# A change to a kernel

A Trainium2 kernel in raw Bass. Each change is traced through the code before it is run; then its result is given, and at the end why.

## The inputs

From the reference program:

~~~python
kernel_name = 'mk_vit_tower_d1_tok_img256_r4_4c53b4'
~~~

The reference program's inputs, by name, type and shape:

~~~text
x: float32 [4, 64, 128, 64]
L0_tok_W: float32 [64, 1152]
L0_attn_dt: float32 [64, 16]
L0_attn_B_w: float32 [16, 64]
L0_attn_C_w: float32 [64, 16]
L0_attn_conv_w: float32 [64, 1, 4]
L0_attn_conv_b: float32 [64]
L0_attn_in_w: float32 [128, 64]
L0_attn_in_b: float32 [128]
L0_attn_out_w: float32 [64, 64]
L0_attn_out_b: float32 [64]
L0_attn_gamma: float32 [64]
L0_attn_beta: float32 [64]
L0_ffn_ln1_w: float32 [64]
L0_ffn_ln2_w: float32 [64]
L0_ffn_wq: float32 [64, 64]
L0_ffn_wk: float32 [32, 64]
L0_ffn_wv: float32 [32, 64]
L0_ffn_wo: float32 [64, 64]
L0_ffn_router_w: float32 [8, 64]
L0_ffn_w1: float32 [8, 170, 64]
L0_ffn_w2: float32 [8, 64, 170]
L0_ffn_w3: float32 [8, 170, 64]
~~~

## The kernel

This version passes the check below. Parts that the changes do not touch are left out, as marked.

~~~python
from contextlib import ExitStack
import numpy as np
import concourse.bass as bass
from concourse import mybir
ALU = mybir.AluOpType
ACT = mybir.ActivationFunctionType
AX = mybir.AxisListType
F32 = mybir.dt.float32
F32R = mybir.dt.float32r
BF16 = mybir.dt.bfloat16
P = 128
BATCH, CHAN, TIME, VARS = 4, 64, 128, 64
PATCH, STRIDE = 16, 8
NPATCH = TIME // STRIDE
TOK = VARS * NPATCH
PAIRS = BATCH // 2
HALF = TOK // 2
NM = NPATCH // 2
NFREQ = PATCH // 2 + 1
STATE = 16
TAPS = 4
HEADS, KV, HD = 4, 2, 16
SBLK = TOK // P
# ... lines 24 to 27 left out
CHUNKS = BATCH * 2
NEG = -1e30
PARAMS = [("in_x", 128), ("in_r", 128), ("ssm_dt", 32), ("ssm_B", 32), ("ssm_C", 128), ("out_w", 128),
          ("wq", 128), ("wq_rot", 128), ("wk", 64), ("wk_rot", 64), ("wv", 32), ("wo", 64), ("router", 16),
# ... lines 32 to 38 stand in the diff
        out[name] = (at, width)
        at += width
    return out, at
# ... lines 42 to 63 stand in the diff
            return ctx.enter_context(nc.sbuf_tensor(name, shape, dt))
        def sem(name):
            return ctx.enter_context(nc.semaphore(name))
        ps = ctx.enter_context(nc.psum_tensor("ps", [P, 8, HALF], F32))
        XSLOT = (NM + 1) * STRIDE * VARS
        early = sb("early", [P, 3 * XSLOT])
        work = sb("work", [P, 12 * TOK + 4])
        params = sb("params", [P, NPARAM])
        masks = sb("masks", [P, 3, P], BF16)
        spec = sb("spec", [P, 3, STRIDE, CHAN])
        H = sb("H", [P, PAIRS, TOK])
        mix = sb("mix", [P, PAIRS, TOK])
        high = sb("high", [P, PAIRS, TOK], F32R)
        low = sb("low", [P, PAIRS, TOK], F32R)
        khigh = sb("khigh", [P, TOK], F32R)
        klow = sb("klow", [P, TOK], F32R)
# ... lines 80 to 86 stand in the diff
            return params[rows, a:a + w]
        def tile(i):
            return work[:, i * TOK:(i + 1) * TOK]
        def cut(t, c):
            return t[:, HALF * c:HALF * (c + 1)]
        xs = [early[:, XSLOT * i:XSLOT * (i + 1)].rearrange("p (m r v) -> p m r v", r=STRIDE, v=VARS) for i in range(3)]
        normed = early[:, 0:2 * TOK].rearrange("p (a t) -> p a t", a=PAIRS)
# ... lines 94 to 100 left out
        dA, cprod, csum, zeros, z, y = tile(5), tile(6), tile(7), tile(8), tile(9), tile(10)
        xpad = work[:, 11 * TOK:12 * TOK + TAPS - 1]
        tokW = work[0:2 * NFREQ, 3 * TOK:7 * TOK].rearrange("k (o c) -> k o c", o=CHAN)
        dft = work[0:2 * NFREQ, 7 * TOK:7 * TOK + PATCH]
# ... lines 105 to 107 left out
        hr = [tile(6), tile(7)]
        prod_cos, prod_sin = tile(8), tile(9)
        cos_t, sin_t = tile(10), tile(11)
# ... lines 111 to 123 left out
        kt_flat = KT[:].rearrange("p i h t -> p (i h t)")
        qt_flat = QT[:].rearrange("p i g t -> p (i g t)")
        NW = EPAIRS * HTILES * P
        w1_high, w1_low, w3_high = kt_flat[:, 0:NW], kt_flat[:, NW:2 * NW], qt_flat[:, 0:NW]
        w3_low = [khigh[:, 0:NW // 2], klow[:, 0:NW // 2]]
        toks = [kt_flat[:, 3 * TOK:4 * TOK], low[:, 1, :], kt_flat[:, 4 * TOK:5 * TOK], kt_flat[:, 5 * TOK:6 * TOK]]
        part_high = [high[:, 0, :], high[:, 1, :]]
# ... lines 131 to 138 stand in the diff
        patches_ready = sem("patches_ready"); h_ready = sem("h_ready")
        centered = sem("centered"); sq_ready = sem("sq_ready"); var_ready = sem("var_ready")
        rstd_ready = sem("rstd_ready"); hn_ready = sem("hn_ready"); xp_ready = sem("xp_ready")
        res_ready = sem("res_ready"); sres_ready = sem("sres_ready"); xconv_ready = sem("xconv_ready")
        ssm_ready = sem("ssm_ready"); dA_ready = sem("dA_ready"); y_ready = sem("y_ready")
        cy_ready = sem("cy_ready"); g_ready = sem("g_ready"); outw_ready = sem("outw_ready"); o_ready = sem("o_ready")
        tot_ready = sem("tot_ready"); bnmean_ready = sem("bnmean_ready"); negmean_ready = sem("negmean_ready")
        sqs_ready = sem("sqs_ready"); vtot_ready = sem("vtot_ready"); bnvar_ready = sem("bnvar_ready")
        bnrstd_ready = sem("bnrstd_ready"); h2_ready = sem("h2_ready")
        centered2 = sem("centered2"); sq2_ready = sem("sq2_ready"); var2_ready = sem("var2_ready")
        s2_ready = sem("s2_ready"); ms_ready = sem("ms_ready"); r_ready = sem("r_ready"); hr_ready = sem("hr_ready")
        rot_ready = sem("rot_ready"); rot_taken = sem("rot_taken"); rot_sum = sem("rot_sum")
# ... lines 151 to 158 stand in the diff
        wo_ready = sem("wo_ready"); x1_ready = sem("x1_ready"); sq3_ready = sem("sq3_ready")
        var3_ready = sem("var3_ready"); inv3_ready = sem("inv3_ready"); flat_ready = sem("flat_ready")
        high3 = sem("high3"); split3 = sem("split3"); base_ready = sem("base_ready")
        tok_in = [sem(f"tok_in{b}") for b in range(BATCH)]
        logit_ready = sem("logit_ready"); rdiff = sem("rdiff"); rexp = sem("rexp"); rw_ready = sem("rw_ready")
        wT_ready = sem("wT_ready"); wT_out = sem("wT_out"); w_stored = sem("w_stored")
        moe_w_in = sem("moe_w_in"); w2_in = sem("w2_in"); w_high = sem("w_high"); w_split = sem("w_split")
        gates_in = [[sem(f"gates_in{b}{q}") for q in range(EPAIRS)] for b in range(BATCH)]
        h1_ready = sem("h1_ready"); h3_ready = sem("h3_ready"); silu_ready = sem("silu_ready"); hid_ready = sem("hid_ready")
        hid_used = sem("hid_used"); y2_ready = sem("y2_ready"); gy_ready = sem("gy_ready"); acc_step = sem("acc_step")
        fin_ready = sem("fin_ready"); fin_out = sem("fin_out")
# ... lines 170 to 182 stand in the diff
        side_order = beats(0, (0, 1)) + tail(0) + beats(1, (2,)) + beats(1, (3,)) + tail(1)
# ... lines 184 to 191 stand in the diff
        for i in range(NSA, len(side_order)):
            name, _, c = side_order[i]
            for e, n in enumerate(moe_when[name + str(c)]):
                moe_at[e].setdefault(n, []).append(i)
        side_bank, side_before, last_on = [], [], {}
        for i, (name, _, c) in enumerate(side_order):
            if name == "pick":
                side_bank.append(None)
                side_before.append(None)
                continue
            bank = (len(side_bank) % 3) if i < NSA else 7 if name == "turn" else 6 + c
            side_before.append(last_on.get(bank))
# ... lines 204 to 210 stand in the diff
        def stack_queries(queue, b):
            p, buf, h0 = b // 2, b % 2, CHAN * (b % 2)
            for grp, part in enumerate((high, high, low)):
                for g in range(KV):
                    src = h0 + 32 * g
                    queue.dma_start(QT[32 * grp:32 * grp + 32, buf, g, :].bitcast(F32),
                                    part[src:src + 32, p, :].bitcast(F32)).then_inc(queries_in[b], 16)
        @block.sync
        def _(sp):
# ... lines 220 to 228 left out
            sp.dma_start(masks[:], masks_d.rearrange("m p s -> p m s")).then_inc(masks_in, 16)
            sp.wait_ge(patches_ready, 1)
            load_x(3)
            sp.wait_ge(cy_ready, UNITS)
            sp.dma_start(cos_t, rope_d[0]).then_inc(rope_in, 16)
# ... lines 234 to 240 stand in the diff
                    sp.wait_ge(logits_t, NB * (b - 1))
                for grp, part in enumerate((khigh, klow, khigh)):
                    for h in range(HEADS):
                        src = 64 * p + 32 * (b % 2) + HD * (h // 2)
# ... lines 245 to 268 stand in the diff
                    rows = slice(CHAN * (b % 2), CHAN * (b % 2) + CHAN)
                    sp.dma_start(toks[b][0:CHAN].bitcast(F32), part_high[p][rows].bitcast(F32)).then_inc(tok_in[b], 16)
                    sp.dma_start(toks[b][CHAN:P].bitcast(F32), part_low[p][rows].bitcast(F32)).then_inc(tok_in[b], 16)
                sp.wait_ge(wT_out, p + 1)
                for j in range(SBLK):
                    sp.dma_start(w_dram[:, 2 * TOK * p:2 * TOK * (p + 1)].rearrange(
                        "e (b j s) -> j b e s", b=2, j=SBLK)[j], wT[16 * j:16 * (j + 1)]).then_inc(w_stored, 16)
# ... lines 276 to 288 left out
        def _(pool):
            done = [0]
            def settle(ins):
                done[0] += 1
                ins.then_inc(pool_step, 1)
                pool.wait_ge(pool_step, done[0])
            pool.memset(spec[:], 0.0).then_inc(spec_blank, 1)
# ... lines 296 to 320 stand in the diff
            def parts_and_base(p):
                for c in range(2):
# ... lines 323 to 326 left out
                    pool.tensor_tensor(h, h, cut(mix[:, p, :], c), ALU.add).then_inc(base_ready, 1)
# ... lines 328 to 353 left out
        def _(act):
            done = [0]
            def settle(ins):
                done[0] += 1
                ins.then_inc(act_step, 1)
                act.wait_ge(act_step, done[0])
# ... lines 360 to 364 left out
            def patches_out(b):
                act.wait_ge(patches_ready, b + 1)
                dst = H[CHAN * (b % 2):CHAN * (b % 2 + 1), b // 2, :].rearrange("c (v m two) -> c two m v", m=NM, two=2)
# ... lines 368 to 414 left out
            for u in range(UNITS):
                m = cut(ms[u // 2], u % 2)
                act.wait_ge(ms_ready, u + 1)
                settle(act.activation(m, m, ACT.Ln, bias=par("eps6")))
                act.activation(m, m, ACT.Exp, scale=-0.5).then_inc(r_ready, 1)
# ... lines 420 to 431 stand in the diff
                p = b // 2
                act.activation(V[:, b, :, :, 0:HD].rearrange("p j g d -> p (j g) d"),
                               ps[:, 4 + b % 2, 2 * P * p:2 * P * (p + 1)].rearrange("p (n d) -> p n d", d=HD),
                               ACT.Copy).then_inc(v_placed, 1)
            for i in range(4):
# ... lines 437 to 443 stand in the diff
                place_values(b)
            def side(i):
                name, a, c = side_order[i]
                bank = side_bank[i]
                if name == "den":
                    n = den_index(a, c)
                    act.wait_ge(den_ready, n + 1)
                    if n >= 2:
                        act.wait_ge(attn_ready, n - 1)
                    settle(act.activation(cut(rden, n % 2), ps[:, bank, :], ACT.Ln))
                    act.activation(cut(rden, n % 2), cut(rden, n % 2), ACT.Exp, scale=-1.0).then_inc(rden_ready, 1)
                elif name == "var":
                    act.wait_ge(var3_ready, 2 * a + c + 1)
                    settle(act.activation(cut(inv3, c), ps[:, bank, :], ACT.Ln, bias=par("eps6")))
                    act.activation(cut(inv3, c), cut(inv3, c), ACT.Exp, scale=-0.5).then_inc(inv3_ready, 1)
                elif name == "pick" and c == 0:
                    act.wait_ge(rdiff, a + 1)
                    act.activation(rt[1], rt[1], ACT.Exp).then_inc(rexp, 1)
                elif name == "turn":
                    act.wait_ge(wT_ready, a + 1)
                    if a:
# ... lines 465 to 471 stand in the diff
                    w = HALF * (half + 1) - max(HALF * half, P * j)
                    G = NG * b + gi
                    if G >= 4:
                        act.wait_ge(pv_done, G - 3)
                    for g in range(KV):
                        n = 2 * G + g
                        bank = 3 + 2 * (n % 2)
                        act.wait_ge(logits_t, n + 1)
                        act.activation(PT[:, G % 4, 2 * g:2 * g + 2, 0:w], ps[:, bank:bank + 2, 0:w], ACT.Exp,
                                       scale=float(HD) ** -0.5).then_inc(probs_ready, 1)
# ... lines 482 to 491 stand in the diff
                    act.wait_ge(stored[k % 2], 16 * (k // 2))
                act.activation(final[:, k % 2], ps[:, 6, 0:256].rearrange("p (b o) -> p b o", b=4),
                               ACT.Copy).then_inc(fin_out, 1)
# ... lines 495 to 515 left out
        def _(dve):
            done = [0]
            def settle(ins):
                done[0] += 1
                ins.then_inc(dve_step, 1)
                dve.wait_ge(dve_step, done[0])
            dve.wait_ge(spec_blank, 1)
            dve.wait_ge(weff_ready, 1)
            lo, hi = slice(0, CHAN), slice(CHAN, P)
            src = ps[:, 7, :].rearrange("p (o r) -> p r o", r=PATCH)
# ... lines 526 to 551 left out
            def mixer_scan(p):
                rows = slice(32 * p, 32 * p + 32)
                for c in range(2):
                    h, first = HALF * c, 1 if c == 0 else 0
# ... lines 556 to 595 left out
            for u in range(UNITS):
                m = cut(ms[u // 2], u % 2)
                dve.wait_ge(s2_ready, u + 1)
                dve.tensor_tensor(m, m, ps[:, 4 + u, :], ALU.mult).then_inc(ms_ready, 1)
                settle(dve.tensor_tensor(cut(normed[:, u // 2, :], u % 2), ps[:, u, :], cut(inv2[u // 2], u % 2), ALU.mult))
            for u in range(UNITS):
                dve.wait_ge(r_ready, u + 1)
# ... lines 603 to 625 stand in the diff
                    if i >= 2:
                        dve.wait_ge(rot_split, i - 1)
                    rotate(i)
                if i:
# ... lines 630 to 653 stand in the diff
            def side(i):
                name, p, c = side_order[i]
                bank = side_bank[i]
# ... lines 657 to 663 stand in the diff
                elif name == "wo":
                    x1 = cut(mix[:, p, :], c)
                    dve.wait_ge(wo_ready, 2 * p + c + 1)
                    dve.tensor_tensor(x1, ps[:, bank, :], cut(normed[:, p, :], c), ALU.add).then_inc(x1_ready, 1)
# ... lines 668 to 702 left out
                elif name == "pick" and c == 3:
                    settle(dve.tensor_tensor(rt[5], rt[5], ident8, ALU.mult))
                    settle(dve.tensor_reduce(r_min, rt[5], AX.X, ALU.min))
                    settle(dve.tensor_tensor(rt[2], ident8, bcast(r_min), ALU.is_equal))
                elif name == "pick":
                    settle(dve.tensor_tensor(rt[3], rt[3], rt[2], ALU.add))
                    settle(dve.scalar_tensor_tensor(r_den, r_m, 1e-9, r_m2, ALU.add, ALU.add))
# ... lines 710 to 727 stand in the diff
                dve.wait_ge(y2_ready, m + 1)
                if k % 2 == 0:
                    dve.wait_ge(gates_in[b][q], 32)
                if m >= 2:
                    kk, qq = divmod(m - 2, EPAIRS)
# ... lines 733 to 749 left out
        def _(pe):
            pe.wait_ge(tokw_in, 32)
            for o in range(CHAN // 2):
                mm = pe.matmul(ps[:, 7, PATCH * o:PATCH * (o + 1)],
                               tokW[:, 2 * o:2 * o + 2, :].rearrange("k o c -> k (o c)"), dft, start=True, stop=True)
            mm.then_inc(weff_ready, 1)
            def patches(b, steps=range(STRIDE)):
# ... lines 757 to 759 left out
                for r in steps:
                    first, last = r == 0, r == STRIDE - 1
                    pe.matmul(ps[0:CHAN, b, :], spec[:, 0, r, :], xb[:, 0:NM, r, :], start=first, stop=last)
                    pe.matmul(ps[CHAN:P, b, :], spec[:, 1, r, :], xb[:, 0:NM, r, :], start=first, stop=False)
                    mm = pe.matmul(ps[CHAN:P, b, :], spec[:, 2, r, :], xb[:, 1:NM + 1, r, :], start=False, stop=last)
                if last:
                    mm.then_inc(patches_ready, 1)
            def one(bank, lhsT, rhs, rows=slice(0, P)):
                return pe.matmul(ps[rows, bank, :], lhsT, rhs, start=True, stop=True)
# ... lines 769 to 813 left out
            pe.matmul(ps[:, 5, 0:1], par("bn_mean"), vtot, start=True, stop=True).then_inc(bnvar_ready, 1)
            for u in range(UNITS):
                pe.wait_ge(h2_ready, u + 1)
                one(u, par("center"), cut(H[:, u // 2, :], u % 2)).then_inc(centered2, 1)
            for u in range(UNITS):
                pe.wait_ge(sq2_ready, u + 1)
# ... lines 820 to 826 stand in the diff
                        for j in range(4):
                            t0 = HALF * (u % 2) + P * j
# ... lines 829 to 863 stand in the diff
                    pe.wait_ge(queries_in[b], 16 * 3 * KV)
                tb, s0, ns, h0, nh = units[i]
                for n in range(nh):
                    h = HEAD_ORDER[h0 + n]
                    at = n * ns * P
                    diag = s0 + ns == tb + 1
                    kt = KT[0:96, b % 2, h, P * s0:P * (s0 + ns)]
                    mm = pe.matmul(ps[:, bank, at:at + ns * P], QT[0:96, b % 2, h // 2, P * tb:P * (tb + 1)], kt,
                                   start=True, stop=not diag)
                    if diag:
                        mm = pe.matmul(ps[:, bank, at + (ns - 1) * P:at + ns * P], ident_b, mask_ts, start=False, stop=True)
                mm.then_inc(scores_ready, 1)
            def prob_unit(b, gi, g):
                half, j = groups[gi]
                n = 2 * (NG * b + gi) + g
                bank = 3 + 2 * (n % 2)
# ... lines 880 to 891 stand in the diff
            def pv_group(G):
                b, gi = divmod(G, NG)
                half, j = groups[gi]
# ... lines 895 to 907 stand in the diff
                    pe.wait_ge(rden_ready, den_index(p, c) + 1)
                elif name == "wo":
# ... lines 910 to 914 left out
                elif name == "turn":
                    pe.wait_ge(wT_out, p + 1)
            def side(i):
                name, p, c = side_order[i]
                bank = side_bank[i]
                if name == "pick":
# ... lines 921 to 927 stand in the diff
                        n = den_index(2 * p + half, c)
                        pe.wait_ge(attn_ready, n + 1)
                        mm = one(bank, par("wo"), attn_n[:, n % 4, :], slice(CHAN * half, CHAN * (half + 1)))
                    mm.then_inc(wo_ready, 1)
                elif name == "var":
                    pe.wait_ge(sq3_ready, 2 * p + c + 1)
                    one(bank, par("chan_mean"), cut(sq3, c)).then_inc(var3_ready, 1)
                elif name == "route":
                    pe.wait_ge(flat_ready, 2 * p + 2)
                    for j in range(SBLK):
                        mm = pe.matmul(ps[:, bank, 16 * j:16 * (j + 1)], flat[:, P * j:P * (j + 1)], par("router"),
                                       start=True, stop=True)
                    mm.then_inc(logit_ready, 1)
# ... lines 941 to 959 stand in the diff
                    if G:
                        pv_group(G - 1)
# ... lines 962 to 967 stand in the diff
                m, i = divmod(n, HTILES)
                k, q = divmod(m, EPAIRS)
# ... lines 970 to 1001 left out
            def finish(k):
# ... lines 1003 to 1009 left out
                for blk in range(4):
                    t0 = HALF * (k % 2) + P * blk
                    pe.matmul(ps[:, 6, CHAN * blk:CHAN * (blk + 1)], H[:, b // 2, t0:t0 + P], par("pick%d" % (b % 2)),
                              start=(blk == 0), stop=False, skip_group_check=True)
                for blk in range(4):
                    mm = pe.matmul(ps[:, 6, CHAN * blk:CHAN * (blk + 1)], acc[:, k % 2, P * blk:P * (blk + 1)],
# ... lines 1016 to 1034 left out
def _constants():
# ... lines 1036 to 1038 left out
    dft = np.concatenate([np.cos(ang), -np.sin(ang)], 0) / np.sqrt(PATCH)
# ... lines 1040 to 1042 left out
    sign = np.where(np.arange(HD) < HD // 2, -1.0, 1.0)[:, None]
    rope = np.stack([np.tile(np.cos(emb).T, (P // HD, 1)), np.tile(sign * np.sin(emb).T, (P // HD, 1))])
    i = np.arange(P)
    masks = np.stack([np.eye(P), np.where(i[None, :] > i[:, None], NEG, 0.0), np.where(i[None, :] < i[:, None], NEG, 0.0)])
    eye64 = np.eye(CHAN)
    chan_mean = _pair_diag(np.full((CHAN, CHAN), 1.0 / CHAN))
# ... lines 1049 to 1055 stand in the diff
            "eps5": np.full((P, 1), 1e-5), "eps6": np.full((P, 1), 1e-6)}
def kernel(**inputs):
    import ml_dtypes
# ... lines 1059 to 1065 left out
    def put(name, value):
        at, w = cols[name]
# ... lines 1068 to 1071 left out
    half = HD // 2
# ... lines 1073 to 1081 left out
    wq, wk = a["L0_ffn_wq"], a["L0_ffn_wk"]
# ... lines 1083 to 1088 left out
    for h in range(HEADS):
        wo[32 * h:32 * h + HD] = a["L0_ffn_wo"][:, HD * h:HD * (h + 1)].T
    put("wo", wo)
    put("router", _pair_diag(a["L0_ffn_router_w"].T))
    put("conv_w", twice(a["L0_attn_conv_w"]))
    for name, v in (("conv_b", a["L0_attn_conv_b"]), ("in_b_x", in_b[:CHAN]), ("in_b_r", in_b[CHAN:]),
# ... lines 1095 to 1101 stand in the diff
        for e in range(EXPERTS):
            t[:, e // 2, HID * (e % 2):HID * (e % 2 + 1)] = w[e].T
        return t.reshape(CHAN, -1)
    w2 = a["L0_ffn_w2"]
    w2t = np.zeros((P, EPAIRS, 4, CHAN), np.float32)
    for q in range(EPAIRS):
        even, odd = w2[2 * q].T, w2[2 * q + 1].T
        cut = P - REST
# ... lines 1110 to 1120 left out
    for name, v in arrays.items():
        v = np.ascontiguousarray(v)
        feed[f"in_{name}"] = v
        args.append(nc.dram_tensor(f"in_{name}", v.shape, _mybir.dt.from_np(v.dtype), kind="ExternalInput").ap())
    args.append(nc.dram_tensor("out_0", (BATCH, TOK, CHAN), F32, kind="ExternalOutput").ap())
# ... lines 1126 to 1128 left out
~~~

## The check

Each version is built for the chip and then run in the instruction-level simulator with its race detector on. The run must end, and the outputs must be finite and agree with the reference within bounds. A version can fail by a data race, a semaphore race, a deadlock, NaN or inf, wrong values, a read of memory that it has not written, or a refusal by the build. The simulator fills memory that was never written with NaN and refuses most reads of bytes that still belong to an earlier tile.

## Change 1, to the kernel above

~~~diff
--- before.py
+++ after.py
@@ -32,7 +32,7 @@
           ("conv_w", 4), ("conv_b", 1), ("in_b_x", 1), ("in_b_r", 1), ("out_b", 1), ("gamma", 1), ("beta", 1),
           ("ln1", 1), ("ln2", 1),
           ("center", 128), ("chan_mean", 128), ("bn_mean", 128), ("den_sel", 128), ("ident", 128),
-          ("ident2", 64), ("pick0", 64), ("pick1", 64), ("expert_id", 8), ("eps5", 1), ("eps6", 1)]
+          ("ident2", 64), ("pick0", 64), ("pick1", 64), ("expert_id", 8), ("eps5", 1), ("eps6", 1), ("head_rows", 4)]
 def param_columns():
     at, out = 0, {}
     for name, width in PARAMS:
@@ -42,22 +42,26 @@
 HEAD_ORDER = [0, 2, 1, 3]
 def max_units():
     units = []
-    for tb in range(SBLK):
-        first = min(tb + 1, 4)
-        for h in range(0, HEADS, 4 // first if first < 3 else 1):
-            units.append((tb, 0, first, h, 4 // first if first < 3 else 1))
-    for tb in range(4, SBLK):
-        n = tb - 3
-        for h in range(0, HEADS, 4 // n if n < 3 else 1):
-            units.append((tb, 4, n, h, 4 // n if n < 3 else 1))
+    for tb, s0 in [(tb, 0) for tb in range(SBLK)] + [(tb, 4) for tb in range(4, SBLK)]:
+        n = min(tb + 1 - s0, 4)
+        heads = 4 // n if n < 3 else 1
+        for h in range(0, HEADS, heads):
+            units.append((tb, s0, n, h, heads))
     return units
+def max_slots(units):
+    first = sum(u[0] < 4 for u in units)
+    slots = [("unit", i) for i in range(len(units))]
+    slots.insert(first + 2, ("turn", 0))
+    return first, slots + [("turn", 1)]
 def prob_groups():
-    return [(1, j) for j in range(SBLK)] + [(0, j) for j in range(SBLK // 2)]
+    return [(0, j) for j in range(SBLK // 2)] + [(1, j) for j in range(SBLK)]
 def vit_tower(nc, x, tok_W, params_d, dft_d, rope_d, masks_d, w1_d, w3_d, w2_d, out):
     cols, NPARAM = param_columns()
     units, groups = max_units(), prob_groups()
     NU, NG = len(units), len(groups)
-    SLOTS = NU + 1
+    FIRST, slot_list = max_slots(units)
+    SLOTS = len(slot_list)
+    ready_at = slot_list.index(("turn", 0)) + 1
     UNITS = 2 * PAIRS
     with ExitStack() as ctx:
         def sb(name, shape, dt=F32):
@@ -80,7 +84,7 @@
         QT = sb("QT", [P, 2, KV, TOK], F32R)
         KT = sb("KT", [P, 2, HEADS, TOK], F32R)
         small = sb("small", [P, 72])
-        negmax = sb("negmax", [32, 2, P], F32R)
+        negmax = sb("negmax", [P, 2, 4, HEADS, 2], F32R)
         w_dram = nc.dram_tensor("routing_weights", [EXPERTS, BATCH * TOK], F32, kind="Internal").ap()
         def par(name, rows=slice(0, P)):
             a, w = cols[name]
@@ -131,8 +135,8 @@
         part_low = [low[:, 0, :], kt_flat[:, 6 * TOK:7 * TOK]]
         sums, sqs, tot, vtot = small[:, 0:4], small[:, 4:6], small[:, 6:7], small[:, 7:8]
         negmean, bnscale = small[:, 8:9], small[:, 9:10]
-        maxima = small[:, 16:48].rearrange("p (h b) -> p h b", h=HEADS)
-        maxima_far = small[:, 48:64].rearrange("p (h b) -> p h b", h=HEADS)
+        maxima = small[:, 16:48].rearrange("p (c j h) -> p c h j", c=2, j=4)
+        maxima_far = small[:, 48:64].rearrange("p (j h) -> p h j", j=4)
         params_in = sem("params_in"); tokw_in = sem("tokw_in"); rope_in = sem("rope_in"); masks_in = sem("masks_in")
         x_in = [sem(f"x_in{b}") for b in range(BATCH)]
         weff_ready = sem("weff_ready"); weff_placed = sem("weff_placed"); spec_blank = sem("spec_blank")
@@ -151,8 +155,8 @@
         rot_high = sem("rot_high"); rot_split = sem("rot_split")
         v_ready = sem("v_ready"); v_placed = sem("v_placed"); v_blank = sem("v_blank"); kt_blank = sem("kt_blank")
         pads_blank = sem("pads_blank")
-        keys_in = [sem(f"keys_in{i}") for i in range(2)]; queries_in = [sem(f"queries_in{b}") for b in range(BATCH)]; m_in = [sem(f"m_in{i}") for i in range(2)]
-        scores_ready = sem("scores_ready"); maxed = sem("maxed"); maxima_ready = sem("maxima_ready")
+        keys_in = [sem(f"keys_in{i}") for i in range(2)]; queries_in = [sem(f"queries_in{b}") for b in range(BATCH)]; maxima_placed = sem("maxima_placed")
+        scores_ready = sem("scores_ready"); maxed = sem("maxed");
         max_turned = sem("max_turned"); negmax_ready = sem("negmax_ready")
         logits_t = sem("logits_t"); probs_ready = sem("probs_ready"); pv_done = sem("pv_done"); o_out = sem("o_out")
         den_ready = sem("den_ready"); rden_ready = sem("rden_ready"); attn_ready = sem("attn_ready")
@@ -170,13 +174,21 @@
         stored = [sem(f"stored{i}") for i in range(2)]
         dve_step = sem("dve_step"); act_step = sem("act_step"); pool_step = sem("pool_step")
         block = ctx.enter_context(nc.Block())
-        rot_items = [(kind, p, c) for p in range(PAIRS) for kind in "qk" for c in range(2)]
+        rot_items = [("q", 0, 0), ("q", 0, 1), ("k", 0, 0), ("k", 0, 1), ("q", 1, 0), ("q", 1, 1)]
         NB = 2 * NG
-        A_FROM, A_TO = 8, 23
-        def a_until(k):
-            return min(SLOTS, max(0, -(-SLOTS * (k + 1 - A_FROM) // (A_TO - A_FROM))))
+        NHALF = NB // 3
+        AHEAD = 27
+        def slots_until(b, k):
+            if k < NHALF:
+                start, left = (ready_at, SLOTS - ready_at) if b == 0 else (AHEAD, SLOTS - AHEAD)
+                return SLOTS * b + start + min(left, -(-left * (k + 1) // (NHALF - 1)))
+            if b == BATCH - 1:
+                return SLOTS * BATCH
+            return SLOTS * (b + 1) + -(-AHEAD * (k + 1 - NHALF) // (NB - NHALF))
+        def slot_bank(b, i):
+            return (SLOTS * b + i) % 3
         def beats(p, batches_den):
-            return [("den", b, c) for b in batches_den for c in (1, 0)]
+            return [("den", b, c) for b in batches_den for c in range(2)]
         def tail(p):
             return ([("wo", p, c) for c in range(2)] + [("var", p, c) for c in range(2)]
                     + [("route", p, 0)] + [("pick", p, i) for i in range(5)] + [("turn", p, 0)])
@@ -184,8 +196,8 @@
         NSA = 7 + 11
         attn_at = {}
         for i in range(NSA):
-            attn_at.setdefault((3, 1 + (22 * i) // NSA), []).append(i)
-        moe_when = {"den0": (2, 3, 4), "wo0": (5, 5, 6), "wo1": (7, 7, 8), "var0": (10, 11, 12), "var1": (10, 11, 13),
+            attn_at.setdefault((BATCH - 1, NHALF + (i * (NB - NHALF)) // NSA), []).append(i)
+        moe_when = {"den1": (2, 3, 4), "wo0": (5, 5, 6), "wo1": (7, 7, 8), "var0": (10, 11, 12), "var1": (10, 11, 13),
                     "route0": (15, 15, 16), "pick0": (17, 17, 18), "pick1": (19, 19, 20), "pick2": (21, 21, 22),
                     "pick3": (23, 23, 24), "pick4": (25, 25, 26), "turn0": (28, 29, 29)}
         moe_at = [{}, {}, {}]
@@ -204,7 +216,7 @@
             side_bank.append(bank)
             last_on[bank] = i
         def den_index(b, c):
-            return 2 * b + 1 - c
+            return 2 * b + c
         def used_after(t):
             m, i = divmod(t, HTILES)
             return 2 * m + 1 + i
@@ -234,7 +246,7 @@
             sp.dma_start(sin_t, rope_d[1]).then_inc(rope_in, 16)
             def stack_keys(b):
                 p, buf = b // 2, b % 2
-                sp.wait_ge(rot_split, 4 * (p + 1))
+                sp.wait_ge(rot_split, 4)
                 if b == 0:
                     sp.wait_ge(kt_blank, 1)
                 if b >= 2:
@@ -245,24 +257,16 @@
                         dst = 32 * grp + HD * (h % 2)
                         sp.dma_start(KT[dst:dst + HD, buf, h, :].bitcast(F32),
                                      part[src:src + HD, :].bitcast(F32)).then_inc(keys_in[buf], 16)
-            def place_maxima(b):
-                sp.wait_ge(negmax_ready, 2 * (b + 1))
-                for part in range(2):
-                    for a in range(2):
-                        at = 96 + 2 * a + part
-                        sp.dma_start(QT[at:at + 1, b % 2, :, :].bitcast(F32).rearrange("p g (j s) -> p (g j) s", s=P),
-                                     negmax[16 * a:16 * (a + 1), part, :].bitcast(F32)).then_inc(m_in[b % 2], 16)
             stack_keys(0)
             stack_keys(1)
-            place_maxima(0)
+            sp.wait_ge(v_ready, 2)
+            sp.wait_ge(rot_split, len(rot_items))
             for rows in (slice(0, CHAN), slice(CHAN, P)):
                 sp.dma_start(w1_raw[rows], w1_d).then_inc(moe_w_in, 16)
                 sp.dma_start(w3_raw[rows], w3_d).then_inc(moe_w_in, 16)
             sp.dma_start(w2.rearrange("p q s o -> p (q s o)"), w2_d).then_inc(w2_in, 16)
-            place_maxima(1)
             for b in (2, 3):
                 stack_keys(b)
-                place_maxima(b)
             for p in range(PAIRS):
                 sp.wait_ge(split3, 2 * (p + 1))
                 for b in (2 * p, 2 * p + 1):
@@ -296,25 +300,24 @@
             pool.memset(xpad[:, 0:TAPS - 1], 0.0).then_inc(pads_blank, 1)
             pool.wait_ge(weff_ready, 1)
             pool.memset(zeros, 0.0).then_inc(pads_blank, 1)
+            pool.wait_ge(pads_blank, 2)
             settle(pool.memset(kt_flat.bitcast(F32), 0.0))
+            pool.wait_ge(params_in, 16)
             for h in range(HEADS):
-                ins = pool.memset(KT[96:98 if h % 2 == 0 else 100, :, h, :].bitcast(F32), 1.0)
-            settle(ins)
-            for h in (1, 3):
-                ins = pool.memset(KT[96:98, :, h, :].bitcast(F32), 0.0)
+                for buf in range(2):
+                    ins = pool.tensor_scalar(KT[96:104, buf, h, :], zeros[96:104], par("head_rows", slice(96, 104))[:, h:h + 1],
+                                             None, ALU.add)
             ins.then_inc(kt_blank, 1)
             pool.wait_ge(kt_blank, 1)
             pool.wait_ge(patches_ready, BATCH)
             flatV = V.rearrange("p b j g d -> p (b j g) d")
             settle(pool.memset(flatV[:, :, HD:32], 0.0))
             pool.memset(flatV[:, :, HD:HD + 1], 1.0).then_inc(v_blank, 1)
-            for i, (kind, p, c) in enumerate(rot_items):
-                rows = slice(0, P) if kind == "q" else slice(64 * p, 64 * p + 64)
-                pool.wait_ge(rot_taken, i + 1)
-                if i:
-                    pool.wait_ge(rot_sum, i)
-                a, b = cut(prod_cos, i % 2)[rows], cut(prod_sin, i % 2)[rows]
+            for i in range(len(rot_items)):
+                pool.wait_ge(rot_taken, 2 * i + 2)
+                a, b = cut(prod_cos, i % 2), cut(prod_sin, i % 2)
                 pool.tensor_tensor(a, a, b, ALU.add).then_inc(rot_sum, 1)
+            pool.wait_ge(rot_split, len(rot_items))
             for b in (2, 3):
                 pool.wait_ge(logits_t, NB * (b - 1))
                 stack_queries(pool, b)
@@ -420,12 +423,8 @@
             def high_part(i):
                 kind, p, c = rot_items[i]
                 act.wait_ge(rot_sum, i + 1)
-                if kind == "q":
-                    dst, rows = cut(high[:, p, :], c), slice(0, P)
-                else:
-                    rows = slice(64 * p, 64 * p + 64)
-                    dst = cut(khigh, c)[rows]
-                act.activation(dst, cut(prod_cos, i % 2)[rows], ACT.Copy).then_inc(rot_high, 1)
+                act.activation(cut(high[:, p, :] if kind == "q" else khigh, c), cut(prod_cos, i % 2),
+                               ACT.Copy).then_inc(rot_high, 1)
             def place_values(b):
                 act.wait_ge(v_ready, b % 2 + 1)
                 act.wait_ge(v_blank, 1)
@@ -437,7 +436,7 @@
                 high_part(i)
             act.wait_ge(rot_split, 4)
             stack_queries(act, 0)
-            for i in range(4, 8):
+            for i in range(4, len(rot_items)):
                 high_part(i)
             stack_queries(act, 1)
             for b in range(BATCH):
@@ -465,7 +464,7 @@
                         act.wait_ge(w_stored, 16 * SBLK * a)
                     act.activation(wT, ps[:, bank, 0:P], ACT.Copy).then_inc(wT_out, 1)
             def output_half(b, half):
-                act.wait_ge(pv_done, NG * b + (SBLK if half else NG))
+                act.wait_ge(pv_done, NG * b + (NG if half else SBLK // 2))
                 act.activation(cut(attn_o[b], half), ps[:, 7, :], ACT.Copy).then_inc(o_out, 1)
             for b in range(BATCH):
                 for gi, (half, j) in enumerate(groups):
@@ -482,10 +481,10 @@
                         for i in attn_at.get((b, 2 * gi + g), []):
                             side(i)
                     if b and gi == 1:
-                        output_half(b - 1, 0)
-                    if gi == SBLK + 1:
-                        output_half(b, 1)
-            output_half(BATCH - 1, 0)
+                        output_half(b - 1, 1)
+                    if gi == SBLK // 2 + 1:
+                        output_half(b, 0)
+            output_half(BATCH - 1, 1)
             def rows_out(k):
                 act.wait_ge(fin_ready, k + 1)
                 if k >= 2:
@@ -603,23 +602,18 @@
                 dve.scalar_tensor_tensor(cut(hr[u // 2], u % 2), cut(normed[:, u // 2, :], u % 2), par("ln1"),
                                          cut(ms[u // 2], u % 2), ALU.mult, ALU.mult).then_inc(hr_ready, 1)
             dve.wait_ge(rope_in, 32)
+            dve.wait_ge(kt_blank, 1)
             def rotate(i):
                 kind, p, c = rot_items[i]
-                rows = slice(0, P) if kind == "q" else slice(64 * p, 64 * p + 64)
                 u = 2 * p + c
                 dve.wait_ge(rot_ready, i + 1)
-                dve.tensor_tensor(cut(prod_cos, i % 2)[rows], ps[rows, u, :], cut(cos_t, c)[rows],
-                                  ALU.mult).then_inc(dve_step, 1)
-                done[0] += 1
-                dve.wait_ge(dve_step, done[0])
-                dve.tensor_tensor(cut(prod_sin, i % 2)[rows], ps[rows, 4 + u, :], cut(sin_t, c)[rows],
-                                  ALU.mult).then_inc(rot_taken, 1)
+                dve.tensor_tensor(cut(prod_cos, i % 2), ps[:, u, :], cut(cos_t, c), ALU.mult).then_inc(rot_taken, 1)
+                dve.tensor_tensor(cut(prod_sin, i % 2), ps[:, 4 + u, :], cut(sin_t, c), ALU.mult).then_inc(rot_taken, 1)
             def low_part(i):
                 kind, p, c = rot_items[i]
-                rows = slice(0, P) if kind == "q" else slice(64 * p, 64 * p + 64)
                 hi, lo = (high[:, p, :], low[:, p, :]) if kind == "q" else (khigh, klow)
                 dve.wait_ge(rot_high, i + 1)
-                dve.tensor_tensor(cut(lo, c)[rows], cut(prod_cos, i % 2)[rows], cut(hi, c)[rows].bitcast(F32),
+                dve.tensor_tensor(cut(lo, c), cut(prod_cos, i % 2), cut(hi, c).bitcast(F32),
                                   ALU.subtract).then_inc(rot_split, 1)
             for i in range(len(rot_items) + 1):
                 if i < len(rot_items):
@@ -630,24 +624,30 @@
                     low_part(i - 1)
             def find_max(b, i):
                 tb, s0, ns, h, nh = units[i]
-                bank = (SLOTS * b + i) % 3
                 dve.wait_ge(scores_ready, NU * b + i + 1)
                 if b and i == 0:
-                    dve.wait_ge(max_turned, b)
-                src = ps[:, bank, 0:nh * ns * P].rearrange("p (h s) -> p h s", h=nh)
-                dst = maxima[:, h:h + nh, tb] if s0 == 0 else maxima_far[:, h:h + nh, tb - 4]
+                    dve.wait_ge(negmax_ready, 4 * b)
+                src = ps[:, slot_bank(b, slot_list.index(("unit", i))), 0:nh * ns * P].rearrange("p (h s) -> p h s", h=nh)
+                dst = maxima[:, tb // 4, h:h + nh, tb % 4] if s0 == 0 else maxima_far[:, h:h + nh, tb - 4]
                 dve.tensor_reduce(dst, src, AX.X, ALU.max).then_inc(maxed, 1)
-            def finish_max(b):
-                dve.wait_ge(maxed, NU * (b + 1))
-                dve.tensor_tensor(maxima[:, :, 4:8], maxima[:, :, 4:8], maxima_far, ALU.max).then_inc(maxima_ready, 1)
-                bank = (SLOTS * b + NU) % 3
-                dve.wait_ge(max_turned, b + 1)
+            def split_max(b, half):
+                dve.wait_ge(maxed, NU * b + (NU if half else FIRST))
+                if half:
+                    settle(dve.tensor_tensor(maxima[:, 1], maxima[:, 1], maxima_far, ALU.max))
                 if b:
-                    dve.wait_ge(m_in[(b - 1) % 2], 16 * 4 * ((b - 1) // 2 + 1))
-                dve.tensor_scalar(negmax[:, 0, :], ps[0:32, bank, 0:P], -1.0, None, ALU.mult).then_inc(negmax_ready, 1)
-                dve.wait_ge(negmax_ready, 2 * b + 1)
-                dve.scalar_tensor_tensor(negmax[:, 1, :], ps[0:32, bank, 0:P], -1.0, negmax[:, 0, :].bitcast(F32),
+                    dve.wait_ge(max_turned, 2 * b - 1 + half)
+                parts = negmax[:, half].rearrange("p j h part -> p part h j")
+                dve.tensor_scalar(parts[:, 0], maxima[:, half], -1.0, None, ALU.mult).then_inc(negmax_ready, 1)
+                dve.wait_ge(negmax_ready, 4 * b + 2 * half + 1)
+                dve.scalar_tensor_tensor(parts[:, 1], maxima[:, half], -1.0, parts[:, 0].bitcast(F32),
                                          ALU.mult, ALU.subtract).then_inc(negmax_ready, 1)
+            def place_max(b, half):
+                dve.wait_ge(max_turned, 2 * b + half + 1)
+                if b >= 2:
+                    dve.wait_ge(logits_t, NB * (b - 1))
+                bank = slot_bank(b, slot_list.index(("turn", half)))
+                for g in range(KV):
+                    dve.tensor_copy(cut(QT[96:104, b % 2, g, :], half), ps[96:104, bank, :]).then_inc(maxima_placed, 1)
             def bcast(col):
                 return col.rearrange("p (n e) -> p n e", e=1).broadcast_to([P, 16, EXPERTS])
             ident8 = par("expert_id").rearrange("p (n e) -> p n e", n=1).broadcast_to([P, 16, EXPERTS])
@@ -657,7 +657,7 @@
                 if name == "den":
                     n = den_index(p, c)
                     dve.wait_ge(rden_ready, n + 1)
-                    dve.wait_ge(o_out, 2 * p + 2 - c)
+                    dve.wait_ge(o_out, 2 * p + c + 1)
                     if n >= 4:
                         dve.wait_ge(wo_ready, c + 1)
                     dve.tensor_tensor(attn_n[:, n % 4, :], cut(attn_o[p], c), cut(rden, n % 2), ALU.mult).then_inc(attn_ready, 1)
@@ -710,18 +710,17 @@
                     settle(dve.reciprocal(r_den, r_den))
                     settle(dve.tensor_tensor(rt[3], rt[3], rt[0], ALU.mult))
                     dve.tensor_tensor(rt[6], rt[3], bcast(r_den), ALU.mult).then_inc(rw_ready, 1)
-            for i in range(NU):
-                find_max(0, i)
-            finish_max(0)
             for b in range(BATCH):
-                if b + 1 < BATCH:
-                    for i in range(NU):
-                        find_max(b + 1, i)
-                    finish_max(b + 1)
-                else:
-                    for k in range(NB):
-                        for i in attn_at.get((b, k), []):
-                            side(i)
+                for kind, i in slot_list:
+                    if kind == "turn":
+                        place_max(b, i)
+                    else:
+                        find_max(b, i)
+                        if i in (FIRST - 1, NU - 1):
+                            split_max(b, 0 if i < FIRST else 1)
+            for k in range(NB):
+                for i in attn_at.get((BATCH - 1, k), []):
+                    side(i)
             def scale_y(m):
                 k, q = divmod(m, EPAIRS)
                 b = k // 2
@@ -820,7 +819,7 @@
                 one(4 + u, par("chan_mean"), cut(sq2[u // 2], u % 2)).then_inc(var2_ready, 1)
             def values():
                 pe.wait_ge(hr_ready, UNITS)
-                pe.wait_ge(rot_taken, 4)
+                pe.wait_ge(rot_taken, 8)
                 for half in range(2):
                     hrows = slice(CHAN * half, CHAN * (half + 1))
                     for u in range(UNITS):
@@ -829,35 +828,41 @@
                             mm = pe.matmul(ps[:, 4 + half, P * u + 32 * j:P * u + 32 * (j + 1)],
                                            hr[u // 2][hrows, t0:t0 + P], par("wv", hrows), start=True, stop=True)
                     mm.then_inc(v_ready, 1)
-            for i, (kind, p, c) in enumerate(rot_items):
+            for kind, p, c in rot_items:
                 u = 2 * p + c
-                src = cut(hr[p], c)
                 if kind == "q":
                     pe.wait_ge(hr_ready, u + 1)
-                    one(u, par("wq"), src)
-                    one(4 + u, par("wq_rot"), src).then_inc(rot_ready, 1)
+                    one(u, par("wq"), cut(hr[p], c))
+                    one(4 + u, par("wq_rot"), cut(hr[p], c)).then_inc(rot_ready, 1)
                 else:
-                    rows = slice(64 * p, 64 * p + 64)
-                    pe.wait_ge(rot_taken, i - 1)
-                    one(u, par("wk"), src, rows)
-                    one(4 + u, par("wk_rot"), src, rows).then_inc(rot_ready, 1)
-                if i == 5:
-                    values()
+                    pe.wait_ge(hr_ready, UNITS - 1 + c)
+                    pe.wait_ge(rot_taken, 2 * c + 2)
+                    for bank, name in ((c, "wk"), (4 + c, "wk_rot")):
+                        for pair in range(PAIRS):
+                            mm = one(bank, par(name), cut(hr[pair], c), slice(64 * pair, 64 * pair + 64))
+                    mm.then_inc(rot_ready, 1)
+            values()
             pe.wait_ge(masks_in, 16)
-            pe.wait_ge(rot_taken, len(rot_items))
+            pe.wait_ge(rot_taken, 2 * len(rot_items))
             ident_b, mask_ts, mask_st = masks[:, 0, :], masks[:, 1, :], masks[:, 2, :]
-            def max_slot(b, i):
-                slot = SLOTS * b + i
-                bank = slot % 3
+            def max_slot(slot):
+                b, at = divmod(slot, SLOTS)
+                bank = slot_bank(b, at)
+                kind, i = slot_list[at]
                 if slot >= 3:
-                    bb, ii = divmod(slot - 3, SLOTS)
-                    if ii == NU:
-                        pe.wait_ge(negmax_ready, 2 * (bb + 1))
+                    last_b, last_at = divmod(slot - 3, SLOTS)
+                    last_kind, last_i = slot_list[last_at]
+                    if last_kind == "turn":
+                        pe.wait_ge(maxima_placed, 4 * last_b + 2 * last_i + 2)
                     else:
-                        pe.wait_ge(maxed, NU * bb + ii + 1)
-                if i == NU:
-                    pe.wait_ge(maxima_ready, b + 1)
-                    pe.transpose(ps[0:32, bank, 0:P], small[:, 16:48], par("ident")).then_inc(max_turned, 1)
+                        pe.wait_ge(maxed, NU * last_b + last_i + 1)
+                if kind == "turn":
+                    pe.wait_ge(negmax_ready, 4 * b + 2 * i + 2)
+                    for j in range(4):
+                        mm = pe.matmul(ps[96:104, bank, P * j:P * (j + 1)],
+                                       negmax[:, i, j].rearrange("p h part -> p (h part)").bitcast(F32), par("ident"),
+                                       start=True, stop=True)
+                    mm.then_inc(max_turned, 1)
                     return
                 if i == 0:
                     pe.wait_ge(keys_in[b % 2], 16 * 12 * (b // 2 + 1))
@@ -880,12 +885,14 @@
                 t0, t1 = max(HALF * half, P * j), HALF * (half + 1)
                 if n == 0:
                     pe.wait_ge(v_placed, 4)
+                if g == 0 and j == 0:
+                    pe.wait_ge(maxima_placed, 4 * b + 2 * half + 2)
                 if n >= 2:
                     pe.wait_ge(probs_ready, n - 1)
                 diag = t0 == P * j
                 for a in range(2):
-                    mm = pe.matmul(ps[:, bank + a, 0:t1 - t0], KT[0:100, b % 2, 2 * g + a, P * j:P * (j + 1)],
-                                   QT[0:100, b % 2, g, t0:t1], start=True, stop=not diag)
+                    mm = pe.matmul(ps[:, bank + a, 0:t1 - t0], KT[0:104, b % 2, 2 * g + a, P * j:P * (j + 1)],
+                                   QT[0:104, b % 2, g, t0:t1], start=True, stop=not diag)
                     if diag:
                         mm = pe.matmul(ps[:, bank + a, 0:P], ident_b, mask_st, start=False, stop=True)
                 mm.then_inc(logits_t, 1)
@@ -895,13 +902,16 @@
                 t0, t1 = max(HALF * half, P * j), HALF * (half + 1)
                 pe.wait_ge(probs_ready, 2 * G + 2)
                 if j == 0 and G:
-                    pe.wait_ge(o_out, 2 * b + (1 - half))
+                    pe.wait_ge(o_out, 2 * b + half)
                 for h in range(HEADS):
                     mm = pe.matmul(ps[32 * h:32 * h + 32, 7, t0 - HALF * half:HALF], V[:, b, j, h // 2, :],
                                    PT[:, G % 4, h, 0:t1 - t0], start=(j == 0), stop=(j == (SBLK - 1 if half else SBLK // 2 - 1)))
                 mm.then_inc(pv_done, 1)
             def side_free(i):
                 if side_before[i] is None:
+                    if i < NSA:
+                        pe.wait_ge(maxed, NU * BATCH)
+                        pe.wait_ge(maxima_placed, 4 * BATCH)
                     return
                 name, p, c = side_order[side_before[i]]
                 if name == "den":
@@ -921,7 +931,7 @@
                     return
                 side_free(i)
                 if name == "den":
-                    pe.wait_ge(o_out, 2 * p + 2 - c)
+                    pe.wait_ge(o_out, 2 * p + c + 1)
                     one(bank, par("den_sel"), cut(attn_o[p], c)).then_inc(den_ready, 1)
                 elif name == "wo":
                     for half in range(2):
@@ -941,19 +951,18 @@
                 elif name == "turn":
                     pe.wait_ge(rw_ready, p + 1)
                     pe.transpose(ps[:, bank, 0:P], rt[6].rearrange("p n e -> p (n e)"), par("ident")).then_inc(wT_ready, 1)
-            for i in range(SLOTS):
-                max_slot(0, i)
+            at = 0
+            while at < ready_at:
+                max_slot(at)
+                at += 1
             for b in range(BATCH):
-                at = 0
-                pe.wait_ge(m_in[b % 2], 16 * 4 * (b // 2 + 1))
                 for gi in range(NG):
                     for g in range(KV):
                         k = 2 * gi + g
                         prob_unit(b, gi, g)
-                        if b + 1 < BATCH:
-                            while at < a_until(k):
-                                max_slot(b + 1, at)
-                                at += 1
+                        while at < slots_until(b, k):
+                            max_slot(at)
+                            at += 1
                         for i in attn_at.get((b, k), []):
                             side(i)
                     G = NG * b + gi
@@ -962,6 +971,8 @@
             pv_group(NG * BATCH - 1)
             pe.wait_ge(w_split, 3)
             pe.wait_ge(w2_in, 16)
+            pe.wait_ge(wT_out, 1)
+            pe.wait_ge(rden_ready, 7)
             w1h, w1l, w3h = (w.rearrange("p (q i c) -> p q i c", q=EPAIRS, i=HTILES) for w in (w1_high, w1_low, w3_high))
             w3l = [w.rearrange("p (q i c) -> p q i c", q=EPAIRS // 2, i=HTILES) for w in w3_low]
             def up(n):
@@ -1049,7 +1060,10 @@
     den_sel = np.zeros((P, P))
     for h in range(HEADS):
         den_sel[32 * h + HD, 32 * h:32 * h + 32] = 1.0
-    return {"dft": dft, "rope": rope, "masks": masks, "center": np.eye(P) - chan_mean, "chan_mean": chan_mean,
+    head_rows = np.zeros((P, HEADS))
+    for o, h in enumerate(HEAD_ORDER):
+        head_rows[96 + 2 * o:98 + 2 * o, h] = 1.0
+    return {"head_rows": head_rows, "dft": dft, "rope": rope, "masks": masks, "center": np.eye(P) - chan_mean, "chan_mean": chan_mean,
             "bn_mean": np.tile(eye64, (2, 2)) / (BATCH * TOK), "den_sel": den_sel, "ident": np.eye(P),
             "ident2": np.tile(eye64, (2, 1)),
             "pick0": np.eye(P)[:, :CHAN], "pick1": np.eye(P)[:, CHAN:], "expert_id": np.tile(np.arange(EXPERTS) - float(EXPERTS), (P, 1)),
@@ -1095,7 +1109,7 @@
                     ("out_b", a["L0_attn_out_b"]), ("gamma", a["L0_attn_gamma"]), ("beta", a["L0_attn_beta"]),
                     ("ln1", a["L0_ffn_ln1_w"]), ("ln2", a["L0_ffn_ln2_w"])):
         put(name, twice(v))
-    for name in ("center", "chan_mean", "bn_mean", "den_sel", "ident", "ident2", "pick0", "pick1", "expert_id", "eps5", "eps6"):
+    for name in ("center", "chan_mean", "bn_mean", "den_sel", "ident", "ident2", "pick0", "pick1", "expert_id", "eps5", "eps6", "head_rows"):
         put(name, const[name])
     def hidden(w):
         t = np.zeros((CHAN, EPAIRS, HTILES * P), np.float32)
~~~

### Trace

1. Hunks in order.
- PARAMS gains `head_rows` (4 columns). `max_units` is refactored; `max_slots` is new; `prob_groups` puts half 0 first.
- `negmax` becomes [P,2,4,4,2]; `maxima` and `maxima_far` change layout.
- `m_in` and `maxima_ready` go; `maxima_placed` comes.
- `rot_items` drops to six, with both pairs' keys joined. `slots_until` and `slot_bank` replace `a_until`. The den order, `attn_at` and `den_index` flip.
- SP: `place_maxima` goes; weight loads get new waits.
- Pool: KT rows 96:104 are written by `tensor_scalar`; the rotation waits change.
- ACT: full-row `high_part`, and the output halves swap.
- DVE: `rotate`, `find_max`, `split_max`, `place_max`.
- PE: joint k matmuls, `values` moved, turns as matmuls, 104-row logits, and waits before the MoE part.
- Host: the `head_rows` constant.

2. Slots. With s0=0, tb 0..3 give 1+2+4+4 = 11 units, so FIRST=11. tb 4..7 give 16, and the far blocks give 1+2+4+4 = 11, so NU=38. Turn 0 is at index 13 and turn 1 at 39; SLOTS=40, `ready_at`=14. NG=12, NB=24, NHALF=8. The unit order equals the old two loops.

3. PE pacing. Before b=0, slots 0..13 run. `slots_until(0,0)` = 14+ceil(26/7) = 18, and k=6 gives 40. k=8 gives 40+2, and k=23 gives 67. For b=1, k=0 gives 40+27+2 = 69, and k=6 gives 80. b=3 reaches 160 at k=6 and stays there. Half 1 starts at k=8, after turn 1 on every trip.

4. Can the turn deadlock? PE slot 13 waits for unit 10's `maxed` and for `negmax_ready` 4b+2. DVE issues `split_max(b,0)` straight after unit 10, then units 11 and 12, then `place_max`, which waits `max_turned` 2b+1. PE slots 11 and 12 need only units 8 and 9. Slot 16 waits `maxima_placed` 4b+2, the two copies. Turn 1 (slot 39) waits unit 35 (slot 36) and `negmax_ready` 4b+4; batch b+1's slot 2 then waits `maxima_placed` 4b+4. No cycle.

5. Buffer reuse on DVE. `find_max(b,0)` waits `negmax_ready` 4b, so both old splits have read `maxima`. `split_max` waits `max_turned` 2b-1 for half 0 (turn (b-1,0)) and 2b for half 1, so `negmax` is free. The second part waits `negmax_ready` 4b+2*half+1 before reading the first. The far merge is settled. Each count matches its increments.

6. QT rows 96:104. For b>=2, does `place_max` overwrite rows in use? It waits `logits_t` NB*(b-1), meaning all of batch b-2. PE issues batch 2's turn 0 during batch 1's second half, so the 24 increments exist by then. Half 1 is copied while half 0 columns are read; the columns differ. PE waits `maxima_placed` 4b+2*half+2 at each half's j=0.

7. Head mapping. The turn's lhsT column is 2*h+part with h a position, so rows 96+2o and 97+2o hold position o. `head_rows[96 + 2 * o:98 + 2 * o, h] = 1.0` with `h` from HEAD_ORDER selects that pair for KT[h]. `HEAD_ORDER[h0 + n]` is the same mapping in the scores. Both g copies hold all eight rows, so the selection is right for each head.

8. Operand legality. The turn writes ps[96:104] from K=128, M=8: column tile 96, which the Trainium skill's TensorE page permits as a start partition. The four column blocks fill 512 columns of one bank. Each has `start=True`, but nothing accumulates, so cleared bits lose nothing. The copy reads PSUM from DVE at partitions 96:104 into the same partitions of SBUF.

9. KT initialization. `zeros` is tile(8), and `prod_cos` is tile(8) too. Could `rotate` overwrite it before Pool reads it? DVE now waits `kt_blank` 1, raised by the last of eight `tensor_scalar`s. They all touch partitions 96..103, which belong to one Q7 core, working in order. Pool waits `pads_blank` 2, raised by the xpad and zeros memsets, and `params_in` 16 for the scalars. The params load itself is in lines left out. SP waits `kt_blank` before the keys, and PE follows through `keys_in`.

10. Rotations. Items: q00, q01, k0, k1, q10, q11. k item c needs units c and 2+c: `hr_ready` 3+c is right. Its banks c and 4+c were used by item c, taken at `rot_taken` 2c+2. Pool waits 2i+2, both products. The removed `rot_sum` wait ordered Pool with itself on alternate buffers; reuse is held because `rotate(i)` waits `rot_split` i-1, which follows sum and high of i-2. `values` writes banks 4 and 5 after `rot_taken` 8, covering k0 and k1. Scores begin after 12.

11. Keys and weights. `rot_split` 4 covers both k items and pair 0's queries; Pool waits 6 before pair 1's. The weight loads lost the indirect order given by `place_maxima(0)` but wait `v_ready` 2 (hr read) and `rot_split` 6 (products and sin/cos read). The definitions of `w1_raw`, `w3_raw` and `w2` are left out, so other aliases cannot be excluded.

12. Outputs on bank 7. Half 0's pv at gi=0 runs after the probs of gi=1 and waits `o_out` 2b. ACT's `output_half(b-1,1)` follows gi=1's exps and needs `pv_done` 12b, issued at gi=0. Half 1's first pv waits 2b+1; `output_half(b,0)` follows gi=5 and needs 12b+4, issued at gi=4. Both proceed.

13. Side work. Item i goes at k = 8+(16i)//18: i=0 at 8, wo0 (i=4) at 11, turn at 20, i=17 (den 3,0) at 23. The first uses of banks 0..2 wait `maxed` 152 and `maxima_placed` 16, both reached by the half 1 entry. wo0 needs `attn_ready` 3, from dens at k=8 to 9. den(3,0) needs `o_out` 7, given at gi=5. `attn_n` slots 4..7 wait `wo_ready` c+1, matching slots 0..3. The late den is (3,1), keyed `den1`, on bank 7, and waits `o_out` 8, the final copy out of that bank.

14. Before MoE, `wT_out` 1 and `rden_ready` 7 free banks 0..2: ACT's turn(0) and den(3,0) are both within its k loop and depend on no MoE instruction. Bank 7's next user follows den1 through `side_before`.

15. Weighing: no printed count fails. The riskiest new access is Pool's read of `zeros` under `prod_cos`, closed by `dve.wait_ge(kt_blank, 1)`; next is the DVE copy into QT, closed by the `logits_t` wait. Remaining doubt lies in the left-out aliases of the earlier weight loads. The forecast is a pass.

Verdict before the run: it passes the check (chance of passing: 77 in 100).

### Result

The version passed the check.

## Why change 1 passed

A near version failed with a data race:

~~~text
PsumBankConflict: PSUM bank conflict (core 0): PE WRITE(ps) and the earlier Activation READ(ps) both use PSUM bank 2, partitions 0-31, and nothing orders them: the earlier instruction is Activation instruction #203 and engine PE is only synchronized with Activation instructions through #202.
Prior Instruction I-791 : ACT Activation wait:S[attn_ready]>=5 out=[dt.float32@work_set+9216:[[12292, 128], [1, 512]]] in=[dt.float32@ps_set+1024:[[4096, 128], [1, 512]], 0, 1, 0] func=ActivationFunctionType.Ln  update:S[act_step]++1
[cut]
~~~

From that version to this one:

~~~diff
--- before.py
+++ after.py
@@ -972,4 +972,6 @@
             pe.wait_ge(w_split, 3)
             pe.wait_ge(w2_in, 16)
+            pe.wait_ge(wT_out, 1)
+            pe.wait_ge(rden_ready, 7)
             w1h, w1l, w3h = (w.rearrange("p (q i c) -> p q i c", q=EPAIRS, i=HTILES) for w in (w1_high, w1_low, w3_high))
             w3l = [w.rearrange("p (q i c) -> p q i c", q=EPAIRS // 2, i=HTILES) for w in w3_low]
~~~

The near version broke at the handover of PSUM bank 2 from the attention side work to the MoE part. Item 17 of `side_order`, den(3,0), gets bank 17 % 3 = 2. The new `attn_at` puts it at k = 8 + (16·17)//18 = 23, after the last exp of the batch loop.

PE's last attention wait is `probs_ready` 96, raised by that exp, so it says nothing about the `Ln` behind it. The near version's message matches: ACT #203 is `Ln`, reads `ps` offset 1024 (bank 2), writes `work` at 9216 (tile 9) and waits `attn_ready` 5, hence n = 6. PE knows ACT only through #202, likely the exp. The PE instruction is not printed; likely it is an MoE matmul.

The old formula gave k = 1 + (22·17)//18 = 21, so two later exps and `probs_ready` 96 covered the read.

`pe.wait_ge(rden_ready, 7)` now waits for the seventh den's `Exp`, which follows its settled `Ln`. `wT_out` 1 is already waited by `side_free` for item 17, since the turn also used bank 2. The rule, from the message and the Trainium skill's PSUM page: two engines on one bank and quadrant must be ordered.

On a chip. No chip run of this version is shown, and a pass in the simulator leaves that open.

The trace in hindsight. The forecast was right. Step 14 decided it: it names `rden_ready` 7 and den(3,0) as what frees the banks, and step 13 places item 17 at k = 23. Step 15 ranked the `zeros` read and the copy into QT as riskiest, while the near version broke at step 14's handover. Steps 9 and 11 rested on left-out lines for the params load and the weight aliases; the pass settles both doubts for the simulator. Recounted and agreeing: 38 units, 40 slots, `ready_at` 14, `maxed` 152, `maxima_placed` 16.

To carry over. When side work that reads PSUM is rescheduled to after the last instruction whose semaphore the other engine waits on, check that the next writer of that bank is still ordered after the moved reader, by a wait on it or on a later instruction that covers it, as `rden_ready` 7 does here through the `Exp`.
